# A change to a kernel

A Trainium2 kernel in raw Bass. Each change is traced through the code before it is run; then its result is given, and at the end why.

## The inputs

From the reference program:

~~~python
kernel_name = 'mk_gnn_resnorm_d4_gnn_r16_0c8bf1'
~~~

The reference program's inputs, by name, type and shape:

~~~text
x: float32 [6250, 256]
src: int32 [106250]
dst: int32 [106250]
edge_weight: float32 [106250]
L0_gnn_weight: float32 [256, 256]
L0_gnn_attn_l: float32 [4, 64]
L0_gnn_attn_r: float32 [4, 64]
L1_gnn_W: float32 [256, 256]
L2_gnn_W1: float32 [256, 256]
L2_gnn_b1: float32 [256]
L2_gnn_W2: float32 [256, 256]
L2_gnn_b2: float32 [256]
L3_gnn_W: float32 [256, 256]
~~~

## The kernel

This version passes the check below. Parts that the changes do not touch are left out, as marked.

~~~python
from contextlib import ExitStack
import concourse.bass as bass
from concourse import mybir
F32 = mybir.dt.float32
F32R = mybir.dt.float32r
BF16 = mybir.dt.bfloat16
I32 = mybir.dt.int32
U32 = mybir.dt.uint32
ALU = mybir.AluOpType
ACT = mybir.ActivationFunctionType
AX = mybir.AxisListType
N, D, E = 6250, 256, 106250
P = 128
NBK = 49
# ... lines 15 to 23 left out
ND = {2: 21, 3: 22}
NB0 = {p: NBK - n for p, n in ND.items()}
DN0 = {2: 0, 3: ND[2] * 7, 4: (ND[2] + ND[3]) * 7}
# ... lines 27 to 29 left out
GB1 = [b for b in range(NBK) if b not in D1]
G1 = {b: n for n, b in enumerate(GB1)}
PW = {b: i for i, b in enumerate([*range(NBW, NBK), *D1])}
NC1 = 13
PERM, FIRST_PAIR, LAST_PAIR = 9, 6, 6
# ... lines 35 to 41 stand in the diff
GB = 13
GROUPS = [0, 7, 14, 21, 28, 35, 42, 46, 49]
NGRP = len(GROUPS) - 1
GROUP_OF = [sum(b >= g for g in GROUPS[1:]) for b in range(NBK)]
DB = 7
# ... lines 47 to 63 left out
NAW, NR = 4, 3
# ... lines 65 to 74 left out
    def wait_ge(self, sem, value):
        if value > self.past.get(sem, 0):
            self.past[sem] = value
            self.e.wait_ge(sem, value)
# ... lines 79 to 82 left out
def by_due(steps):
    return sorted(steps, key=lambda x: x[0])
def follow_first(groups, blocks_before):
# ... lines 86 to 124 left out
    return by_due(V_), by_due(S_), by_due(T_)
# ... lines 126 to 129 left out
def follow_late():
# ... lines 131 to 167 left out
    for _, g in waiting:
# ... lines 169 to 177 left out
    return by_due(V_), by_due(S_), by_due(T_)
BUILD0 = [("tops",), ("cellhot", 0), ("pieces",), ("pick", 0), ("pick2", 0), ("pack", 0), ("full", 0), ("over", 0), ("less", 0), ("slots", 0), ("load", 0),
          *(("place", 0, c) for c in range(NC))]
FIRST = [follow_first([g], 0) for g in range(EARLY)] + [follow_late()]
def first_early():
    out = [[] for _ in range(NBK)]
# ... lines 184 to 194 left out
def first_order():
# ... lines 196 to 205 left out
    for _, (kind, b, *_) in FIRST[EARLY][2]:
# ... lines 207 to 212 left out
def chunks_of(p):
    return (len(GB1) if p == 1 else NB0[p]) * NC
def dense_of(p, k):
    return min(ND[p] * NBK, LEAD[p] + k * (ND[p] * NBK - LEAD[p]) // (chunks_of(p) - SLACK[p]))
def early_units(p, k):
    return min(AHEAD[3], TAIL * max(0, k + 1 - (chunks_of(2) - SLACK[2]))) if p == 2 else 0
# ... lines 219 to 223 left out
def pace():
    work = [17.9 if b >= NBW else 14.4 if b in D1 else 11.5 for b in BORDER]
    scale = (chunks_of(1) - FIRST_PAIR - LAST_PAIR) / sum(work)
# ... lines 227 to 244 left out
    done = [(NC * (b + 1), b) for b in range(chunks_of(p) // NC)]
    for i in range(NBK - chunks_of(p) // NC):
        done.append((min(k for k in range(chunks_of(p) + 1) if dense_of(p, k) >= NBK * (i + 1)), NB0[p] + i))
    return sorted(done)
ORDER = {0: list(range(NBK)), **{p: [b for _, b in complete(p)] for p in (1, 2, 3)}}
PLACE = {p: {b: i for i, b in enumerate(order)} for p, order in ORDER.items()}
# ... lines 251 to 367 left out
BUILD = build_steps()
# ... lines 369 to 413 left out
def general(nc, ctx, a, out, XS, TAB, settled):
    sb = lambda n, s, d=F32: ctx.enter_context(nc.sbuf_tensor(n, s, d))
# ... lines 416 to 439 left out
    pe0, n_ = {}, 2
# ... lines 441 to 444 left out
    loads = 3 * 3 + 1 + 4 + 2
# ... lines 446 to 448 left out
    def vector(e):
        n = [0]
        def done(ins, name=None):
            ins.then_inc(s_gv, 1)
            n[0] += 1
            if name is not None:
                at[name] = n[0]
# ... lines 456 to 459 left out
        for s_, v in settled():
# ... lines 461 to 468 left out
        e.wait_ge(s_gd, 16 * loads)
# ... lines 470 to 560 left out
    def tensor(e):
# ... lines 562 to 565 left out
        e.wait_ge(s_gd, 16 * loads)
# ... lines 567 to 618 left out
    def sync(e):
        def dma(dst, src, s_):
            e.dma_start(dst, src).then_inc(s_, 16)
        e.wait_ge(s_gv, at["begin"])
        for t_, n_ in ((gki[0], "dst"), (gki[1], "src"), (gw, "edge_weight")):
            dma(t_[0:112, :], a[n_][0:112 * EC].rearrange("(p c) -> p c", c=EC), s_gd)
            dma(t_[112:127, :], a[n_][112 * EC:127 * EC].rearrange("(p c) -> p c", c=EC), s_gd)
            dma(t_[127:128, 0:ETAIL], a[n_][127 * EC:E].rearrange("(p c) -> p c", p=1), s_gd)
        dma(GX[:, :, :].rearrange("p b d -> p (b d)"), XS, s_gd)
        for t_, n_ in zip(gW, ("L1_gnn_W", "L2_gnn_W1", "L2_gnn_W2", "L3_gnn_W")):
            dma(t_[:, :, :], a[n_].rearrange("(t p) d -> p t d", p=P), s_gd)
        for t_, n_ in zip(gb, ("L2_gnn_b1", "L2_gnn_b2")):
            dma(t_[:, :], a[n_].rearrange("(o d) -> o d", o=1).to_broadcast([P, D]), s_gd)
        for q in (1, 2, 3, 4):
            dma(TAB[q][0:1, :], gz[0:1, 0:D], s_gz)
        for q in (1, 2, 3, 4):
            for b in range(NBK):
                e.wait_ge(s_gv, at["tab", q, b])
                dma(TAB[q][1 + b * P:1 + b * P + rows_of(b), :], GA[0:rows_of(b), b, :], s_gs)
        for b in range(NBK):
            e.wait_ge(s_gv, at["norm", 4, b])
            dma(out[b * P:b * P + rows_of(b), :], GX[0:rows_of(b), b, :], s_go)
        e.wait_ge(s_go, NBK * 16)
    return vector, scalar, tensor, gpsimd, sync
def program(nc, a, out):
# ... lines 644 to 649 left out
    with ExitStack() as ctx:
# ... lines 651 to 656 left out
        def tiles(stack):
            return lambda n, s, d=F32: stack.enter_context(nc.sbuf_tensor(n, s, d))
        whole = ExitStack()
        sb = tiles(whole)
# ... lines 661 to 665 left out
        d1, d2, d3 = (sb(f"d{i}", [P, NBK]) for i in range(3))
# ... lines 667 to 670 left out
        half = lambda t_, i: t_[:, (i % 2) * D:(i % 2 + 1) * D]
# ... lines 672 to 674 left out
        last = ExitStack()
        sb = tiles(last)
        HH = sb("HH", [P, 2, NBK, D], F32R)
        cr = [sb(f"cr{i}", [P, PB_, 512], F32R) for i in range(2)]
        br = [sb(f"br{i}", [P, PB_, 512], BF16) for i in range(3)]
        last.close()
        passes = ExitStack()
        sb = tiles(passes)
        H = sb("H", [P, NBK, D])
# ... lines 684 to 689 stand in the diff
        win = sb("win", [P, 3, HC * P], I32)
        fst, rowi = sb("fst", [P, 2], I32), sb("rowi", [P, 1], U32)
        fstf, row98, o98, part, thr = (sb(n_, [P, 1]) for n_ in ("fstf", "row98", "o98", "part", "thr"))
        irep16 = sb("irep16", [P, 16, 6], BF16)
        dhb = [sb(f"dhb{i}", [P, 3 * DB, 16, 6], BF16) for i in range(2)]
# ... lines 695 to 710 left out
        early.close()
        late = ExitStack()
        sb = tiles(late)
# ... lines 714 to 717 left out
        late.close()
        sb = tiles(passes)
# ... lines 720 to 728 left out
        S = sb("S", [P, HC, P], BF16)
        soh = [sb(f"soh{i}", [P, CB, D], BF16) for i in range(NB)]
        doh = [sb(f"doh{i}", [P, P, CB], BF16) for i in range(NB)]
        atp = [sb(f"atp{i}", [P, 512], BF16) for i in range(4)]
        wdoh = [sb(f"wdoh{i}", [P, 3, P, CB], BF16) for i in range(NB)]
        awp = [sb(f"awp{i}", [P, 512]) for i in range(3)]
        atf = [sb(f"atf{i}", [P, 512]) for i in range(2)]
        cf = [sb(f"cf{i}", [P, 512]) for i in range(2)]
# ... lines 737 to 747 stand in the diff
        clf = [sb(f"clf{i}", [P, NPOS]) for i in range(2)]
        clw = [sb(f"clw{i}", [P, NPOS]) for i in range(2)]
        payw = sb("payw", [P, len(PW), 3, NC], BF16)
        cell = sb("cell", [P, NBK, NC], BF16)
        lowerb, onesb, identb = (sb(n_, [P, P], BF16) for n_ in ("lowerb", "onesb", "identb"))
        prefix = sb("prefix", [P, NC * NPOS], BF16)
        prefixT = sb("prefixT", [P, NC * NMP], BF16)
        celltop, owntop = sb("celltop", [P, NMP], BF16), sb("owntop", [P, 2 * NMP], BF16)
# ... lines 756 to 761 stand in the diff
        onehots = ExitStack()
        M = [tiles(onehots)(f"M{i}", [P, P]) for i in range(NM)] + M_more
        onehots.close()
        Mr = [sb(f"Mr{i}", [P, P], F32R) for i in range(NM)]
        idx = sb("idx", [P, NBK, NC], U32)
        dlo, wD = sb("dlo", [P, NBK, NC]), sb("wD", [P, NBK, NC])
        iot, ident, ones = sb("iot", [P, P]), sb("ident", [P, P]), sb("ones", [P, P])
        pid = sb("pid", [P, 1])
        base128 = sb("base128", [P, NBK])
        W0 = sb("W0", [P, 2, 264])
# ... lines 772 to 778 stand in the diff
        R = [sb(f"R{i}", [P, 2 * D], F32R) for i in range(NR - 1)]
        turned2 = ExitStack()
        xT += [tiles(turned2)(f"xT{i}", [P, 2, P]) for i in range(NX // 2, NX)]
        turned2.close()
        R.append(sb(f"R{NR - 1}", [P, 2 * D], F32R))
        fourth = ExitStack()
        sb = tiles(fourth)
        key4, idx4 = sb("key4", [P, NMP, 2, SELF + 1]), sb("idx4", [P, NMP, 2, NCOL + NOWN], U32)
        degrees_ = ExitStack()
        sb = tiles(degrees_)
# ... lines 789 to 791 left out
        degrees_.close()
        sb = tiles(fourth)
# ... lines 794 to 796 left out
        fourth.close()
        sb = tiles(passes)
# ... lines 799 to 813 left out
        heads = lambda t_: t_.rearrange("p (h d) -> p h d", h=4)
# ... lines 815 to 818 left out
        s_io, s_tr, s_xt, s_pj, s_ev = sem("s_io"), sem("s_tr"), sem("s_xt"), sem("s_pj"), sem("s_ev")
        s_mm, s_nt, s_st, s_wn, s_tot = sem("s_mm"), sem("s_nt"), sem("s_st"), sem("s_wn"), sem("s_tot")
# ... lines 821 to 829 left out
        s_la = [sem(f"s_la{i}") for i in range(NAW)]
        s_t2 = [sem(f"s_t2{i}") for i in range(2)]
# ... lines 832 to 836 left out
        s_g4 = [sem(f"s_g4{i}") for i in range(NG4)]
# ... lines 838 to 840 left out
        L = {n: sem(f"l_{n}") for n in ("w0", "dst0", "dst1", "row", "atl", "atr", "sN", "sNt", "dN", "dNt", "src", "win",
                                        "W1", "W2", "W3", "W4", "b1", "b2")}
# ... lines 843 to 845 left out
        MOFF = {1: 0, 2: chunks_of(1), 3: chunks_of(1) + chunks_of(2), 4: chunks_of(1) + chunks_of(2) + chunks_of(3)}
        block_of = lambda p, k: GB1[k // NC] if p == 1 else k // NC
        def pass_gather(p, k):
            return 2 * NBK + MOFF[p] + k
# ... lines 850 to 853 left out
        def project_at(p, i):
            return NBK + (p - 1) * NBK + i
        def project_of(p, b):
            return PRODUCT0["table", b] if p == 1 else project_at(p, PLACE[p - 1][b])
# ... lines 858 to 866 left out
        def slot_free(w, n):
# ... lines 868 to 870 left out
            elif m < MOFF[2]:
                w.wait_ge(s_mm, m + 1)
# ... lines 873 to 917 left out
        def rows_in(p):
            return H if p == 2 else H4
# ... lines 920 to 936 left out
        PIECE0 = [sum(PB_ * len(blocks_of(g)) for g, _ in PIECES[:j]) for j in range(len(PIECES) + 1)]
# ... lines 938 to 941 left out
        def closings():
# ... lines 943 to 948 left out
            return by_due(out)
        CLOSE4 = closings()
        CLOSED4 = {s_: at_ for at_, s_ in CLOSE4}
        FINISH4 = [(at_, g) for at_, g in by_due([(max(CLOSED4[s_] for s_ in blocks_of(g)) + 3, g) for g in range(NSG)])]
        NORMAL4 = by_due([(at_ + 6 + 2 * i, s_) for at_, g in FINISH4 for i, s_ in enumerate(blocks_of(g))])
        ORDER4 = [s_ for _, s_ in NORMAL4]
        def vector(e):
            w = Lane(e)
            n = [0]
            def done(ins, name=None):
                ins.then_inc(s_v, 1)
                n[0] += 1
                if name is not None:
                    at[name] = n[0]
                return n[0]
# ... lines 964 to 986 left out
            for s_ in ("sN", "sNt", "dN", "dNt"):
                w.wait_ge(L[s_], 16)
# ... lines 989 to 995 left out
            w.wait_ge(L["dst0"], 16)
            w.wait_ge(L["dst1"], 16)
# ... lines 998 to 1010 left out
            w.wait_ge(L["w0"], 16)
            w.wait_ge(L["atl"], 16)
            w.wait_ge(L["atr"], 16)
# ... lines 1014 to 1056 left out
            w.wait_ge(L["row"], 16)
# ... lines 1058 to 1065 left out
            def soft(g, i):
# ... lines 1067 to 1069 left out
                bc = lambda t_: t_[:, s7].unsqueeze(2).to_broadcast([P, n7, 4])
# ... lines 1071 to 1084 left out
                else:
                    done(e.tensor_tensor(B_, A_, bc(amx), ALU.mult), ("soft", g, 5))
            def norm0(g, i):
# ... lines 1088 to 1091 left out
                elif i < 5:
                    w.wait_ge(s_sq, g + 1)
                    newton(("rstd", 0, g), i - 1, rstd[:, sg, 0], q2[:, sg, 0], [t_[:, sg, 0] for t_ in rq])
# ... lines 1095 to 1105 left out
            def first(step):
# ... lines 1107 to 1111 left out
                elif kind == "mul":
                    after(("soft", min(GROUP_OF[b], EARLY), 5))
                    done(e.tensor_tensor(heads(H[:, b, :]), heads(H[:, b, :]),
                                         alb[:, b, :].unsqueeze(2).to_broadcast([P, 4, 64]), ALU.mult), ("mul", b))
# ... lines 1116 to 1120 left out
                elif kind == "sum":
                    w.wait_ge(l_x[b // 6], 16)
                    after(("mix", b))
                    done(e.tensor_tensor(heads(X[:, b, :]), heads(X[:, b, :]),
                                         hb[b % 3][:, 0:64].unsqueeze(1).to_broadcast([P, 4, 64]), ALU.add), ("sum", 0, b))
                else:
                    statistics(0, kind, b)
            def early_group(g, part):
                for _, step in FIRST[g][0][(slice(0, 3), slice(3, -5), slice(-5, None))[part]]:
# ... lines 1130 to 1132 left out
            w.wait_ge(L["win"], 3 * 16)
            done(e.tensor_copy(KD.bitcast(F32), KD), "KD")
            done(e.tensor_copy(KS.bitcast(F32), KS), "KS")
            spread = lambda t_, c0, c1: t_[:, :, :].rearrange("p b (h c) -> p c h b", h=2)[:, c0:c1, :, :]
            q = 0
            for t_, c in ((dlo, 0), (idx, 1), (wD, 2)):
                for c0, c1 in ((0, 5), (5, HC)):
                    w.wait_ge(s_wn, q + 1)
                    src_ = (PH, PR)[q % 2][:, 0:(c1 - c0) * 98].rearrange("p (c h b) -> p c h b", h=2, b=NBK)
                    if c == 0:
                        done(e.tensor_tensor(spread(t_, c0, c1), src_, base128[:, :].unsqueeze(1).unsqueeze(1)
                                             .to_broadcast([P, c1 - c0, 2, NBK]), ALU.subtract), ("wn", q))
                    else:
                        done(e.tensor_copy(spread(t_, c0, c1), src_), ("wn", q))
                    q += 1
            early_group(0, 2)
            flat = lambda t_: t_[:, :, :].rearrange("p b c -> p (b c)")
# ... lines 1150 to 1178 left out
            def digit_hots(r):
                key = lambda t_, m_: (t_[:, DB * r:DB * (r + 1), :].rearrange("p b (g i) -> p (b g) i", i=6).unsqueeze(2)
                                      .to_broadcast([P, 3 * DB, m_, 6]))
                rep = lambda m_: irep16[:, 0:m_, :].unsqueeze(1).to_broadcast([P, 3 * DB, m_, 6])
# ... lines 1183 to 1185 left out
            def digit_sums(r):
# ... lines 1187 to 1189 left out
                done(e.tensor_tensor(m6[0:96, :, :], (PC, PR)[r % 2][0:96, 0:DB * 48].rearrange("p (b n) -> p b n", n=48),
                                     mask6[0:96, :, :].rearrange("p a i -> p (a i)").unsqueeze(1).to_broadcast([96, DB, 48]),
# ... lines 1192 to 1213 left out
            for i in range(4):
                newton("d1n", i, d1[:, :], degI[:, :], [t_[:, :] for t_ in rt])
# ... lines 1216 to 1224 left out
            for _, step in FIRST[EARLY][0][:16]:
                first(step)
            early_group(4, 2)
            for _, step in FIRST[EARLY][0][16:]:
                first(step)
            def sums_there(b):
                if b in D1:
                    w.wait_ge(s_u1, NC1 * (D1.index(b) + 1))
                else:
                    w.wait_ge(s_mm, NC * (G1[b] + 1))
            def sums(p, b):
# ... lines 1236 to 1238 left out
                if b < NB0[p]:
                    w.wait_ge(s_mm, MOFF[p] + NC * (b + 1))
                    return PA[b % 2][:, 0:D]
                w.wait_ge(s_dn, DN0[p] + (b - NB0[p] + 1) * 7)
                return PB[(b - NB0[p]) % 2][:, 0:D]
            def follow(p, step):
# ... lines 1245 to 1248 left out
                hbi = hb[i % 3][:, :]
                sl = slice(b, b + 1)
# ... lines 1251 to 1255 left out
                elif kind == "wmask":
# ... lines 1257 to 1260 left out
                    done(e.tensor_scalar(dk[:, sl], weights, 1.0, 0.0, ALU.add, ALU.is_gt), ("dk", b))
# ... lines 1262 to 1265 left out
                elif kind == "own":
                    w.wait_ge(L["b1" if p == 2 else "b2"], 16)
                    rows_there(w, p, b)
                    if i < 3:
                        w.wait_ge(s_tr, turn_at(p + 1, 0))
                    elif p == 2:
# ... lines 1272 to 1278 stand in the diff
                    done(e.scalar_tensor_tensor(out=hbi, in0=sums(p, b), scalar=d2[:, sl], in1=hbi,
                                                op0=ALU.mult, op1=ALU.add), ("bias", b) if p == 3 else ("sum", 2, b))
                elif kind == "rest":
                    after(("sum", 2, b) if p == 2 else ("bias", b))
                    done(e.scalar_tensor_tensor(out=hbi, in0=PA[b % 2][:, D:2 * D], scalar=d2[:, sl], in1=hbi,
                                                op0=ALU.mult, op1=ALU.add), ("rest", p, b))
                elif kind == "sum" and p == 3:
                    after(("rest", 3, b) if b < NB0[3] else ("bias", b))
                    done(e.scalar_tensor_tensor(out=X[:, b, :], in0=hbi, scalar=0.0, in1=X[:, b, :],
                                                op0=ALU.max, op1=ALU.add), ("sum", 3, b))
                elif kind == "sum":
                    w.wait_ge(s_xs, 16 * NGRP)
                    done(e.scalar_tensor_tensor(out=X[:, b, :], in0=sums(p, b), scalar=d1[:, sl], in1=X[:, b, :],
# ... lines 1292 to 1297 left out
                elif kind.startswith("newton"):
                    w.wait_ge(s_sq, NGRP + (0 if p == 1 else NBK) + i + 1)
                    newton(("rstd", p, b), int(kind[6:]), rstd[:, b, 0:wide2], q2[:, b, 0:wide2], [t_[:, b, 0:wide2] for t_ in rq])
                elif kind == "nmr":
                    after((("rstd", p, b), 3))
                    done(e.scalar_tensor_tensor(out=nmr[:, sl], in0=mv[:, b, 0:1], scalar=-1.0, in1=rstd[:, b, 0:1],
                                                op0=ALU.mult, op1=ALU.mult), ("nmr", p, b))
                else:
                    done(e.tensor_tensor(d2[:, sl], rstd[:, b, 1:2], dk[:, sl], ALU.mult), ("d2", b))
            def onehot(p, k):
                m = MOFF[p] + k
                b, c = block_of(p, k), k % NC
                w.wait_ge(s_mm, m - (NM1 if p == 1 else NM) + 1)
# ... lines 1311 to 1315 left out
                if p > 1:
                    slot, _ = gather_of(pass_gather(p, k))
                    both = R[m % NR]
                    w.wait_ge(s_rw, m - MOFF[2] + 1)
                    done(e.scalar_tensor_tensor(out=both[:, D:2 * D], in0=G[slot][:, 0:D], scalar=wD[:, b, c:c + 1],
                                                in1=both[:, 0:D].bitcast(F32), op0=ALU.mult, op1=ALU.subtract), ("low", m))
            def degrees(i):
# ... lines 1323 to 1325 left out
                for q in range(0, g, 2):
                    g2 = min(2, g - q)
                    done(e.tensor_tensor(column_pair(B, q)[:, :, 0:g2], irep2[:, :, 0:g2],
                                         lof[:, c0 + q:c0 + q + g2].unsqueeze(1).to_broadcast([P, P, g2]), ALU.is_equal))
                g2 = 2 - g % 2
                done(e.tensor_tensor(high_pairs(B, g, g2), irep2[:, 0:NBK, 0:g2].unsqueeze(1).to_broadcast([P, g // g2, NBK, g2]),
                                     hi[:, c0:c0 + g].rearrange("p (q g) -> p q g", g=g2).unsqueeze(2).to_broadcast([P, g // g2, NBK, g2]),
                                     ALU.is_equal), ("degS", i))
            twos = lambda t_: t_.rearrange("p c (t v) -> p c t v", v=2)
            def merge(i):
                part_ = lambda q: merging[:, 300 * q:300 * q + 300]
                full = lambda q: part_(q).rearrange("p (g b) -> p g b", b=NBK + 1)
                there, row, mine, t_, both = (full(q) for q in range(5))
# ... lines 1339 to 1354 left out
                elif i == 1:
                    done(e.tensor_copy(key4[:, :, :, SELF], pid[:, :].unsqueeze(2).to_broadcast([P, NMP, 2])))
                    done(e.scalar_tensor_tensor(out=row[:, :, 0:NBK], in0=dst_[:, :, 0:NBK], scalar=-1.0,
                                                in1=base128[:, :].unsqueeze(1).to_broadcast([P, NMP, NBK]), op0=ALU.add, op1=ALU.add))
                    done(e.scalar_tensor_tensor(out=okey, in0=odst, scalar=-1.0, in1=base128[:, MB0:MB1].unsqueeze(2).to_broadcast([P, 2 * NMP, 2]),
# ... lines 1360 to 1365 left out
                elif x == 1:
                    done(e.scalar_tensor_tensor(out=t_, in0=src_, scalar=float(1 - P * h), in1=mine, op0=ALU.add, op1=ALU.mult))
                    done(e.scalar_tensor_tensor(out=okey, in0=osrc, scalar=float(1 - P * h), in1=omine, op0=ALU.add, op1=ALU.mult))
                elif x == 2:
                    done(e.scalar_tensor_tensor(out=key4[:, :, h, 0:NCOL], in0=t_[:, :, 0:NBK + 1:2], scalar=-1.0, in1=t_[:, :, 1:NBK + 1:2],
                                                op0=ALU.add, op1=ALU.add))
                    done(e.tensor_scalar(own4(key4, h), own6(okey), -1.0, None, ALU.add))
                elif x == 3:
                    done(e.tensor_tensor(t_, row, mine, ALU.mult))
                    done(e.tensor_tensor(both[:, :, 0:NCOL], mine[:, :, 0:NBK + 1:2], mine[:, :, 1:NBK + 1:2], ALU.max))
                elif x == 4:
                    done(e.tensor_tensor(idx4[:, :, h, 0:NCOL], t_[:, :, 0:NBK + 1:2], t_[:, :, 1:NBK + 1:2], ALU.add))
# ... lines 1378 to 1382 left out
            def behind_(step):
# ... lines 1384 to 1394 left out
                if kind == "tops":
# ... lines 1396 to 1407 left out
                    done(e.tensor_tensor(top[:, owns, :], cell[:, owns, :], owntop[:, :].unsqueeze(2).to_broadcast([P, 2 * NMP, NC]),
# ... lines 1409 to 1420 left out
                elif kind == "pieces":
# ... lines 1422 to 1436 left out
                elif kind == "cellhot":
# ... lines 1438 to 1442 left out
                    if i >= 2:
                        w.wait_ge(s_rk, i - 1)
                        w.wait_ge(s_rk2, i - 1)
                        after(("load", i - 2))
                    w.wait_ge(s_du, i + 1)
                    done(e.tensor_tensor(twos(O_[:, :, :]), twos(celltab[:, own, :].unsqueeze(1).to_broadcast([P, NC, NPOS])),
                                         celld[j][:, :, :].unsqueeze(2).to_broadcast([P, NC, NPOS // 2, 2]), ALU.is_equal))
                    done(e.tensor_tensor(twos(OT[j][:, :, :]), twos(celltop[:, :].unsqueeze(1).to_broadcast([P, NC, NMP])),
                                         topd[j][:, :, :].unsqueeze(2).to_broadcast([P, NC, NMP // 2, 2]), ALU.is_equal), ("cellhot", i))
# ... lines 1452 to 1485 left out
                elif kind == "load":
# ... lines 1487 to 1489 left out
                    for q in range(q_):
                        done(e.tensor_tensor(twos(OHP[:, :, q, :]), payd[j][:, :, q, :].unsqueeze(2).to_broadcast([P, NC, NPOS // 2, 2]),
                                             twos(OH[j][:, :, :]), ALU.mult), ("load", i))
# ... lines 1493 to 1497 left out
                elif kind == "pairhot":
                    n_ = BATCH0[i] + step[2]
                    j0, g = BATCHES[n_][1][0], len(BATCHES[n_][1])
                    value = lambda q, m_: clb[j][:, q, j0:j0 + g].unsqueeze(1).to_broadcast([P, m_, g])
# ... lines 1502 to 1514 left out
                    if b >= NBW:
                        after(("doh", n_))
                        done(e.tensor_tensor(wdoh[n_ % NB][:, 0:2, :, 0:g], doh[n_ % NB][:, :, 0:g].unsqueeze(1).to_broadcast([P, 2, P, g]),
                                             clb[j][:, 2:4, j0:j0 + g].unsqueeze(2).to_broadcast([P, 2, P, g]), ALU.mult), ("weighted", n_))
# ... lines 1519 to 1527 left out
                elif kind == "split":
                    w.wait_ge(L["src"], 3 * 16)
# ... lines 1530 to 1545 left out
                elif kind == "dinv" and b == 1:
                    w.wait_ge(s_sq3, 1)
                    for i in range(4):
                        newton("d3n", i, d3[:, :], degS[:, :], [t_[:, :] for t_ in rs])
# ... lines 1550 to 1566 left out
            def aggregate(p):
# ... lines 1568 to 1570 left out
                end, ahead = chunks_of(p), HOT_AHEAD if p == 1 else 1
# ... lines 1572 to 1587 left out
            for k, step in HEAD_STEPS[0]:
                if k >= chunks_of(3):
# ... lines 1590 to 1595 left out
            def close(s):
                ps = bank4(s)
                if s in DENSE4:
                    g = s // 4
                    w.wait_ge(s_e4, NHEAD)
                    w.wait_ge(s_p4, PIECES.index((g, PB_ - 1)) + 1 if g else 0)
                else:
                    w.wait_ge(s_m4, max(u for u, x in enumerate(USES4) if MB0 + x[1] == s) + 1)
                done(e.scalar_tensor_tensor(out=X[:, s, :], in0=ps[:, 0:D], scalar=d3[:, s:s + 1], in1=X[:, s, :],
                                            op0=ALU.mult, op1=ALU.add))
                w.wait_ge(s_v, n[0])
                done(e.scalar_tensor_tensor(out=X[:, s, :], in0=ps[:, D:2 * D], scalar=d3[:, s:s + 1], in1=X[:, s, :],
                                            op0=ALU.mult, op1=ALU.add), ("sum", 4, s))
# ... lines 1609 to 1616 left out
            def roots(f):
# ... lines 1618 to 1620 left out
                for i in range(4):
                    newton(("rstd", 4, g), i, rstd[:, s_, 0], q2[:, s_, 0], [t_[:, s_, 0] for t_ in rq])
# ... lines 1623 to 1628 left out
                done(e.tensor_scalar(Mr4[u % NM4][:, :], iot4[:, :], key4[:, s_ // 2, s_ % 2, c:c + 1], None, ALU.is_equal), ("M4", u))
# ... lines 1630 to 1633 left out
            def last_pass():
                steps = [(PIECE0[j - 1] + 0.8 if j else -2.0, cast, j) for j in range(0, len(PIECES), 2)]
                steps += [(at_, close, s_) for at_, s_ in CLOSE4]
                steps += [(at_ + 0.2, measure, s_) for at_, s_ in CLOSE4]
                steps += [(at_, finish, f) for f, (at_, _) in enumerate(FINISH4)]
                steps += [(at_ + 2, roots, f) for f, (at_, _) in enumerate(FINISH4)]
                steps += [(use_at(u - NM4) + 1.0, hot4, u) for u in range(len(USES4))]
                steps += [(use_at(LAST_USE4[n_ - NR4] if n_ >= NR4 else n_ - 8) + 2.0, low4, n_) for n_ in range(len(CHUNKS4))]
                for _, do, x in by_due(steps):
                    do(x)
# ... lines 1644 to 1648 left out
        def scalar(e):
            w = Lane(e)
            def dma(dst, src, s_):
                e.dma_start(dst, src).then_inc(s_, 16)
            dma(W0[:, :, 0:D], a["L0_gnn_weight"].rearrange("(t p) d -> p t d", p=P), L["w0"])
            dma(atl[:, :], a["L0_gnn_attn_l"].rearrange("(o h) d -> o (h d)", o=1).to_broadcast([P, D]), L["atl"])
# ... lines 1655 to 1662 stand in the diff
                    w.wait_ge(s_pj, project_with(i - places(i)) + 1)
                e.copy(xT_of(i)[:, :, :].rearrange("p t n -> p (t n)"), turns(i)[:, 0:D]).then_inc(s_xt, 1)
            def rows(b):
                w.wait_ge(s_pj, PRODUCT0["rows", b] + 1)
                e.copy(H[:, b, :], PB[b % 2][:, 0:D])
                e.copy(alb[:, b, :], PB[b % 2][:, D:D + 4]).then_inc(s_ev, 1)
            def table(p, b):
                i = PLACE[p - 1][b]
                w.wait_ge(s_pj, project_of(p, b) + 1)
# ... lines 1672 to 1678 left out
                elif p == 2:
                    w.wait_ge(s_v, at["d2", b])
                    if i >= 2:
                        w.wait_ge(s_t2[i % 2], 16 * (i // 2))
                    rows_, d_ = tst[:, i % 2, :], d2
                elif p == 3:
                    built(w)
                    w.wait_ge(s_v, at["bad4"] if KEYS_AT <= b < NB0[2] or b >= NBK - 6 else 0)
                    rows_, d_ = H4[:, b, :], d2
                else:
                    w.wait_ge(s_v, max(at["d3"], at["own", 2, b]))
                    w.wait_ge(s_dn, DN0[3])
                    rows_, d_ = H[:, b, :], d3
                e.activation(rows_, projected(p, b)[:, 0:D], ACT.Copy, scale=d_[:, b:b + 1]).then_inc(s_ev, 1)
                if p == 4:
                    w.wait_ge(s_ev, project_at(p, i) + 1)
                    w.wait_ge(s_t4[i % 4], 16 * (i // 4))
                    dma(TAB[4][b * P:b * P + rows_of(b), :], H[0:rows_of(b), b, :], s_t4[i % 4])
# ... lines 1697 to 1720 left out
            def follow(p, step):
                kind, b = step
                if kind == "relu":
                    w.wait_ge(s_v, at["rest", 2, b] if b < NB0[2] else at["sum", 2, b])
                    hbi = hb[PLACE[2][b] % 3][:, :]
                    e.activation(hbi, hbi, ACT.Relu).then_inc(s_hid, 1)
# ... lines 1727 to 1752 left out
            def weight_columns(i):
                w.wait_ge(s_v, at["wn", 5])
                w.wait_ge(s_mm, COLUMNS[i][-1] - NG + 1)
                for ks in runs_of(COLUMNS[i]):
                    slot, _ = gather_of(pass_gather(1, ks[0]))
# ... lines 1758 to 1760 left out
            def weighted_rows(p, k):
                m = MOFF[p] + k
                slot, arrived = gather_of(pass_gather(p, k))
                w.wait_ge(s_g[slot], arrived)
                w.wait_ge(s_mm, m - NR + 1)
                if m < MOFF[2] + NR:
                    w.wait_ge(s_pj, project_at(2, NBK))
                e.activation(R[m % NR][:, 0:D], G[slot][:, 0:D], ACT.Copy, scale=wD[:, k // NC, k % NC:k % NC + 1]).then_inc(s_rw, 1)
            def high(q):
                b = HEAD_BLOCKS[q]
                w.wait_ge(s_dn, DN0[4])
# ... lines 1772 to 1774 left out
            def behind_(step):
                if step[0] == "high":
                    high(step[1])
                elif step[0] == "dup":
                    i, b = step[1], BORDER[step[1]]
                    w.wait_ge(s_v, max(at["load", i - 2] if i >= 2 else 0, at["cells"], at["pay1"], at["piece2"] if b in PW else 0))
                    e.copy(celld[i % 2][:, :, :], cell[:, b, :].unsqueeze(2).to_broadcast([P, NC, 2]))
                    e.copy(topd[i % 2][:, :, :], top[:, b, :].unsqueeze(2).to_broadcast([P, NC, 2]))
                    if b in PW:
                        e.copy(payd[i % 2][:, :, 2:5, :], payw[:, PW[b], :, :].rearrange("p q c -> p c q").unsqueeze(3).to_broadcast([P, NC, 3, 2]))
                    e.copy(payd[i % 2][:, :, 0:2, :], pay2[:, b, :, :].rearrange("p q c -> p c q").unsqueeze(3).to_broadcast([P, NC, 2, 2])).then_inc(s_du, 1)
# ... lines 1786 to 1877 left out
            w.wait_ge(s_pj, PRODUCT0["rows", NBK - 1] + 1)
# ... lines 1879 to 1897 left out
            def rows4_(n_):
                w.wait_ge(s_g4[n_ % NG4], 16 * (n_ // NG4 + 1))
                w.wait_ge(s_m4, LAST_USE4[n_ - NR4] + 1 if n_ >= NR4 else 0)
                if n_ < NR4:
                    w.wait_ge(s_mm, MOFF[4])
# ... lines 1903 to 1915 left out
        def tensor(e):
            w = Lane(e)
            def turn(i, src):
# ... lines 1919 to 1921 left out
                if i == turn_at(3, 0):
                    w.wait_ge(s_ev, project_at(2, NBK))
# ... lines 1924 to 1926 left out
            def first_rows(b):
# ... lines 1928 to 1936 left out
                e.matmul(ps[:, D:D + 4], xs[:, 1, :], W0[:, 1, D + 4:D + 8], start=False, stop=True).then_inc(s_pj, 1)
            def multiply(p, b, Wt):
# ... lines 1939 to 1949 left out
                e.matmul(ps, xt[:, 1, :], Wt[:, 1, 0:D], start=False, stop=True).then_inc(s_pj, 1)
            def windows(q):
                src_ = (KD.bitcast(F32), KS.bitcast(F32), KW)[q // 2]
                if q == 0:
                    w.wait_ge(L["win"], 3 * 16)
# ... lines 1955 to 1977 left out
            def follow(p, step):
# ... lines 1979 to 1985 left out
                else:
                    if p < 3:
                        w.wait_ge(L[WS[p + 1]], 16)
# ... lines 1989 to 2015 left out
            def behind_(step):
# ... lines 2017 to 2056 left out
                elif kind == "permute":
                    c = step[2]
                    q_ = 5 if b in PW else 2
                    w.wait_ge(s_v, max(at["place", i, c], at["load", i]))
# ... lines 2061 to 2126 left out
            def unit(p, u):
# ... lines 2128 to 2141 left out
                w.wait_ge(s_la[n_ % NAW], 16 * (n_ // NAW + 1))
# ... lines 2143 to 2157 left out
            def aggregate(p):
                other = behind(p, 2)
                end = chunks_of(p)
                for k in range(end):
# ... lines 2162 to 2176 left out
                    if c == 0 and b < 2 and p == 2:
                        w.wait_ge(s_ev, project_at(2, NBK))
# ... lines 2179 to 2184 left out
                    if p == 1:
                        w.wait_ge(s_wc, 1 + next(i for i, ks in enumerate(COLUMNS) if k in ks))
                        w.wait_ge(s_g[slot], arrived)
                        e.matmul(ps, M[m % NM1][:, :], G[slot][:, 0:D + 1], start=c == 0, stop=c == NC - 1).then_inc(s_mm, 1)
                    else:
                        e.matmul(ps, Mr[m % NM][:, :], R[m % NR][:, :], start=c == 0, stop=c == NC - 1).then_inc(s_mm, 1)
# ... lines 2191 to 2194 left out
                if p < 3:
                    for u in range(early_units(p, end - 1), AHEAD[p + 1]):
# ... lines 2197 to 2202 left out
            for _, step in FIRST[EARLY][2]:
# ... lines 2204 to 2207 left out
            w.wait_ge(L["W4"], 16)
# ... lines 2209 to 2245 left out
            with e.Else():
                w.wait_ge(s_v, at["all"])
                w.wait_ge(s_ev, project_at(4, NBK))
# ... lines 2249 to 2255 left out
        def gpsimd(e):
            w = Lane(e)
            io = lambda t_, pat, base=0, cm=0: e.iota(t_, pat, base=base, channel_multiplier=cm,
# ... lines 2259 to 2265 left out
            def rows(i):
                slot, _ = gather_of(i)
# ... lines 2268 to 2272 left out
            for b in range(NBK):
                if b == ROW_AT:
                    w.wait_ge(s_v, at["rowi"])
                    e.indirect_dma_start(keyi[0:98, :], None, a["dst"].rearrange("(n o) -> n o", o=1),
                                         bass.IndirectOffsetOnAxis(ap=rowi[0:98, 0:1], axis=0)).then_inc(L["row"], 16)
                if b == WINDOW_AT:
                    w.wait_ge(s_v, at["sti"])
                    for t_, n_ in ((KD, "dst"), (KS, "src"), (KW, "edge_weight")):
                        e.indirect_dma_start(t_, None, a[n_].rearrange("(n o) -> n o", o=1),
                                             bass.IndirectOffsetOnAxis(ap=sti[0:98, 0:1], axis=0)).then_inc(L["win"], 16)
# ... lines 2283 to 2285 left out
            ct = lambda t_, pat, base: e.iota(t_, pat, base=base, channel_multiplier=0,
# ... lines 2287 to 2299 left out
            def aggregate(p):
                if p == 1:
                    w.wait_ge(s_tb1, NBK * 16)
                else:
                    stored = s_t2 if p == 2 else s_t3
                    w.wait_ge(stored[0], 16 * ((NBK + 1) // 2))
                    w.wait_ge(stored[1], 16 * (NBK // 2))
                for k in range(chunks_of(p)):
                    slot, _ = gather_of(pass_gather(p, k))
# ... lines 2309 to 2328 left out
        def sync(e):
            w = Lane(e)
            def dma(dst, src, s_):
                e.dma_start(dst, src).then_inc(s_, 16)
            w.wait_ge(s_v, at["z_nodes"])
            for i, (n_, s_) in enumerate((("dst", "dN"), ("src", "sN"))):
                dma(nodes[0:48, i, :], a[n_][0:48 * P].rearrange("(b p) -> b p", p=P), L[s_])
                dma(nodes[48:49, i, 0:LAST], a[n_][48 * P:N].rearrange("(o p) -> o p", o=1), L[s_ + "t"])
            dma(fst[0:127, :], a["dst"][0:127 * EC].rearrange("(p c) -> p c", c=EC)[:, 0:2], L["dst0"])
            dma(fst[127:128, :], a["dst"][127 * EC:127 * EC + 2].rearrange("(p c) -> p c", p=1), L["dst1"])
            w.wait_ge(s_v, at["z_x"])
            for i in range(8):
                dma(X[:, 6 * i:6 * i + 6, :], a["x"][6 * i * P:(6 * i + 6) * P, :].rearrange("(b p) d -> p b d", p=P), l_x[i])
            dma(X[0:LAST, 48, :], a["x"][48 * P:N, :], l_x[8])
            def store(p, b):
                r, i = rows_of(b), PLACE[p - 1][b]
                w.wait_ge(s_ev, project_of(p, b) + 1)
                if p == 1:
                    w.wait_ge(s_sc, min(b + 1, NRAW))
                    dma(TAB[p][b * P:b * P + r, :], H[0:r, b, :], s_tb1)
                elif p == 2:
                    dma(TAB[p][b * P:b * P + r, :], tst[0:r, i % 2, :], s_t2[i % 2])
                else:
                    dma(TAB[p][b * P:b * P + r, :], H4[0:r, b, :], s_t3[i % 2])
            def keep(kind, i, m_):
# ... lines 2354 to 2356 left out
                if kind == "keep":
                    if m_ == 0:
                        dma(AT0[:, b * 512:(b + 1) * 512], atf[i % 2][:, :], s_af[i % 2])
                        return
                    n_ = i * (NKEPT - 1) + KEPT.index(m_) - 1
                    dma(AT[m_, :, b * 512:b * 512 + wid], atp[n_ % 4][:, 0:wid], s_ap[n_ % 4])
                else:
                    n_ = weighed_before(i) * NSG + m_
                    dma(AW[b - NBW, :, m_ * 512:m_ * 512 + wid], awp[n_ % 3][:, 0:wid], s_wp[n_ % 3])
            def load(p, n_):
                i = DN0[p] + n_
                w.wait_ge(s_dn, i - NAW + 1)
# ... lines 2369 to 2375 stand in the diff
                w.wait_ge(s_v, at["pad"])
# ... lines 2377 to 2382 stand in the diff
            def stores(p):
                return [(d + 1, (store, p + 1, s_[1])) for d, s_ in FOLLOW[p][1] if s_[0] == "table"]
            for b in range(NBK):
                store(1, b)
                if b + 1 in GROUPS:
                    g = GROUP_OF[b]
                    dma(XS[:, GROUPS[g] * D:GROUPS[g + 1] * D], X[:, group(g), :].rearrange("p b d -> p (b d)"), s_xs)
            blocks_in = lambda r: range(7 * r, min(7 * r + 7, NBK - 1)) if r < 7 else [NBK - 1]
            def rows_back(r, table):
                if r < 7:
                    n_ = len(blocks_in(r))
                    dma(H[:, 7 * r:7 * r + n_, :], table[7 * r * P:(7 * r + n_) * P, :].rearrange("(b p) d -> p b d", p=P), s_h3[r])
                else:
                    dma(H[0:LAST, NBK - 1, :], table[(NBK - 1) * P:N, :], s_h3[r])
            def reload2(r):
                i = max(PLACE[1][b] for b in blocks_in(r))
                w.wait_ge(s_u1, NC1 * len(D1))
                w.wait_ge(s_tb1, 16 * NBK)
                w.wait_ge(s_t2[0], 16 * (i // 2 + 1))
                w.wait_ge(s_t2[1], 16 * ((i + 1) // 2))
                rows_back(r, TAB[2])
            stored = {s_[2]: d for d, s_ in stores(1)}
# ... lines 2405 to 2419 stand in the diff
                counts, loaded, _ = head_place(n)
                dma(cr[counts][:, part[0]:part[-1] + 1, :].bitcast(F32),
                    AT0[:, (b0 + part[0]) * 512:(b0 + part[-1] + 1) * 512].rearrange("p (b c) -> p b c", c=512), loaded)
            w.wait_ge(s_dn, DN0[4])
            for n in range(NHEAD - 4):
# ... lines 2425 to 2429 left out
            with e.Else():
                w.wait_ge(s_v, at["all"])
                w.wait_ge(s_ev, project_at(4, NBK))
# ... lines 2433 to 2435 left out
                def load_piece(j):
# ... lines 2437 to 2440 left out
                    dma(br[j % 3][:, :, 0:wide(g)],
                        AT[g, :, b0 * 512:(b0 + PB_) * 512].rearrange("p (b c) -> p b c", c=512)[:, :, 0:wide(g)], s_ld[j % 3])
                def store_block(s):
                    r = rows_of(s)
                    w.wait_ge(*normalized(4, s))
                    dma(out[s * P:s * P + r, :], X[0:r, s, :], s_out)
                steps = [(PIECE0[j - 4] + 8.0 if j >= 4 else j - 8.0, load_piece, j) for j in range(len(PIECES))]
                steps += [(at_ + 24, store_block, s_) for at_, s_ in NORMAL4]
                for _, do, x in by_due(steps):
                    do(x)
                e.wait_ge(s_out, NBK * 16)
        passes.close()
        whole.close()
        def settled():
            return [(s_v, at["all"]), (s_ev, project_at(4, NBK)), (s_nm, 3 * NBK - len(SHARED)), (s_ng, len(SHARED)), (s_mm, MOFF[4]), (s_dn, DN0[4]),
                    (s_xt, turn_at(4, NBK)), (s_tb1, 16 * NBK), (s_t2[0], 16 * ((NBK + 1) // 2)), (s_t2[1], 16 * (NBK // 2)), (s_t3[0], 16 * ((NBK + 1) // 2)),
# ... lines 2457 to 2464 left out
def kernel(**inputs):
# ... lines 2466 to 2469 left out
    arrays, args = {}, {}
    for name, v in inputs.items():
        v = np.ascontiguousarray(v)
        arrays[f"in_{name}"] = v
        args[name] = nc.dram_tensor(f"in_{name}", v.shape, mybir.dt.from_np(v.dtype), kind="ExternalInput").ap()
    out = nc.dram_tensor("out_0", (N, D), F32, kind="ExternalOutput").ap()
    program(nc, args, out)
    r = run(nc, [arrays], core_ids=[0])
    return r.results[0]["out_0"]
~~~

## The check

Each version is built for the chip and then run in the instruction-level simulator with its race detector on. The run must end, and the outputs must be finite and agree with the reference within bounds. A version can fail by a data race, a semaphore race, a deadlock, NaN or inf, wrong values, a read of memory that it has not written, or a refusal by the build. The simulator fills memory that was never written with NaN and refuses most reads of bytes that still belong to an earlier tile. The race detector takes semaphore waits and drains, with what follows from them, as order. Queue order serves between TensorE's matmuls and transposes, except in the row-tile case below; on another engine it does not order a compute instruction's write after an earlier compute instruction's read, whatever the distance. It also counts as data races, when nothing orders them, two engines on one PSUM bank and 32-partition quadrant, reads included; two matmuls from different row tiles of one tiling mode into one bank and quadrant; and two Pool instructions in which different Q7 cores both read or both write the same 16 partitions, the cores being counted from each operand's start partition. A wait on an engine's compute instruction covers its earlier compute instructions. Most reads of SBUF or PSUM bytes last written under another tensor's name are refused, padding included.

## Change 1, to the kernel above

~~~diff
--- before.py
+++ after.py
@@ -35,7 +35,7 @@
 NM1, HOT_AHEAD = 7, 4
 CB, NB = 2, 4
 NBT = (NPOS + CB - 1) // CB
-AHEAD, LEAD, SLACK = {2: 6, 3: 26}, {2: 28, 3: 40}, {2: 10, 3: 24}
+AHEAD, LEAD, SLACK = {2: 6, 3: 26}, {2: 28, 3: 49}, {2: 10, 3: 24}
 TAIL = 2
 EPS = 1e-5
 NG, NM, NX = 7, 4, 4
@@ -684,6 +684,7 @@
         rows4 = ExitStack()
         sb = tiles(rows4)
         H4 = sb("H4", [P, NBK, D])
+        aw = [sb(f"aw{i}", [P, 7, P]) for i in range(NAW)]
         rows4.close()
         early = ExitStack()
         sb = tiles(early)
@@ -737,11 +738,6 @@
         cellsG = sb("cellsG", [P, 2, NMP, NBK + 1], BF16)
         ownG = sb("ownG", [P, 2, 2 * NMP, 2], BF16)
         pay2 = sb("pay2", [P, NBK, 2, NC], BF16)
-        pieces = ExitStack()
-        sb = tiles(pieces)
-        aw = [sb(f"aw{i}", [P, 7, P]) for i in range(NAW)]
-        pieces.close()
-        sb = tiles(passes)
         slots, most = sb("slots", [P, NC]), sb("most", [P, NC])
         top, topA = sb("top", [P, NBK, NC], BF16), sb("topA", [P, NBK, NC], BF16)
         clb = [sb(f"clb{i}", [P, 5, NPOS], BF16) for i in range(2)]
@@ -756,6 +752,7 @@
         counted = [sb(f"counted{i}", [P, len(TG) + 1], BF16) for i in range(2)]
         fill2 = sb("fill2", [P, FILL_C])
         M_more = [sb(f"M{i}", [P, P]) for i in range(NM, NM1)]
+        behind_pieces = sb("behind_pieces", [P, 136])
         W2 = sb("Wt1", [P, 2, D])
         Gs = sb("Gs", [P, NG, D + 1])
         G = [Gs[:, i, :] for i in range(NG)]
@@ -772,7 +769,7 @@
         W3 = sb("Wt2", [P, 2, D])
         tst = sb("tst", [P, 2, D])
         W4, W4r = W0, tst
-        b1, b2 = (sb(f"bc{i}", [P, D]) for i in range(2))
+        b1, b2 = sb("bc0", [P, D]), tst[:, 0, :]
         hb = [sb(f"hb{i}", [P, D]) for i in range(3)]
         atl, atr, wtmp = hb
         xT = [sb(f"xT{i}", [P, 2, P]) for i in range(NX // 2)]
@@ -1272,7 +1269,7 @@
                         w.wait_ge(s_tr, turn_at(3, i - 2))
                     else:
                         after(("sum", 3, ORDER[3][i - 3]))
-                    done(e.scalar_tensor_tensor(out=hbi, in0=rows_in(p)[:, b, :], scalar=d2[:, sl], in1=(b1 if p == 2 else b2)[:, :],
+                    done(e.scalar_tensor_tensor(out=hbi, in0=rows_in(p)[:, b, :], scalar=d2[:, sl], in1=(b1[:, :] if p == 2 else b2),
                                                 op0=ALU.mult, op1=ALU.add), ("own", p, b))
                 elif kind == "bias" or kind == "sum" and p == 2:
                     after(("own", p, b))
@@ -1655,8 +1652,7 @@
             dma(atr[:, :], a["L0_gnn_attn_r"].rearrange("(o h) d -> o (h d)", o=1).to_broadcast([P, D]), L["atr"])
             for t_, n_, s_ in ((W1, "L1_gnn_W", "W1"), (W2, "L2_gnn_W1", "W2"), (W3, "L2_gnn_W2", "W3"), (W4r, "L3_gnn_W", "W4")):
                 dma(t_[:, :, :], a[n_].rearrange("(t p) d -> p t d", p=P), L[s_])
-            for t_, n_, s_ in ((b1, "L2_gnn_b1", "b1"), (b2, "L2_gnn_b2", "b2")):
-                dma(t_[:, :], a[n_].rearrange("(o d) -> o d", o=1).to_broadcast([P, D]), L[s_])
+            dma(b1[:, :], a["L2_gnn_b1"].rearrange("(o d) -> o d", o=1).to_broadcast([P, D]), L["b1"])
             def turned(i):
                 w.wait_ge(s_tr, i + 1)
                 if i >= places(i):
@@ -2369,7 +2365,7 @@
                 if i == 0:
                     built(w)
                 if i == NAW - 1:
-                    w.wait_ge(s_pj, project_at(2, NBK))
+                    w.wait_ge(s_mm, MOFF[2])
                 dma(aw[i % NAW][:, :, :].rearrange("p s d -> p (s d)"),
                     AW[NB0[p] - NBW + n_ // 7, :, (n_ % 7) * 7 * P:(n_ % 7 + 1) * 7 * P], s_la[i % NAW])
             def sources():
@@ -2377,6 +2373,10 @@
                 dma(keyS[0:112, :], a["src"][0:112 * EC].rearrange("(p c) -> p c", c=EC), L["src"])
                 dma(keyS[112:127, :], a["src"][112 * EC:127 * EC].rearrange("(p c) -> p c", c=EC), L["src"])
                 dma(keyS[127:128, 0:ETAIL], a["src"][127 * EC:E].rearrange("(p c) -> p c", p=1), L["src"])
+            def second_bias():
+                w.wait_ge(s_t2[0], 16 * ((NBK + 1) // 2))
+                w.wait_ge(s_t2[1], 16 * (NBK // 2))
+                dma(b2, a["L2_gnn_b2"].rearrange("(o d) -> o d", o=1).to_broadcast([P, D]), L["b2"])
             def loads(p):
                 free = lambda u: min(k for k in range(chunks_of(p) + 1) if dense_of(p, k) >= u)
                 return [(free(max(0, 7 * (n_ - NAW + 1))), (load, p, n_)) for n_ in range(ND[p] * 7)]
@@ -2405,15 +2405,15 @@
             free = UNITS1[-1][-1] + 4
             reload_at = [max(free + r * (chunks_of(1) - free) // 6, *(stored[b] + 4 for b in blocks_in(r))) for r in range(6)]
             for _, (do, *args) in by_due(stores(1) + [(d + 1, (keep, *s_)) for d, s_ in BUILD[1] if s_[0] in ("keep", "keepw")]
-                                         + [(BUILD[1][-1][0] + 2, s_) for _, s_ in loads(2)[:NAW - 1]]
+                                         + [(BUILD[1][-1][0] + 2 if n_ < NAW - 1 else chunks_of(1), s_) for n_, (_, s_) in enumerate(loads(2)[:NAW])]
                                          + [(reload_at[r], (reload2, r)) for r in range(6)]):
                 do(*args)
             reload2(6)
             reload2(7)
-            at_once = [(min(k for k in range(chunks_of(2) + 1) if k == chunks_of(2) or dense_of(2, k) >= 7 * (DN0[3] + n_ - NAW + 1)) + 1, (load, 3, n_)) for n_ in range(NAW)]
-            for _, (do, *args) in by_due(loads(2)[NAW - 1:] + [(6, (sources,))] + stores(2) + [(min(d, chunks_of(2) - 1), s_) for d, s_ in at_once]):
+            at_once = [(min(k for k in range(chunks_of(2) + 1) if k == chunks_of(2) or dense_of(2, k) >= 7 * (DN0[3] + n_ - NAW + 1)) + 1, (load, 3, n_)) for n_ in range(7)]
+            for _, (do, *args) in by_due(loads(2)[NAW:] + [(6, (sources,)), (10, (second_bias,))] + stores(2) + [(min(d, chunks_of(2) - 1), s_) for d, s_ in at_once]):
                 do(*args)
-            for _, (do, *args) in loads(3)[NAW:]:
+            for _, (do, *args) in loads(3)[7:]:
                 do(*args)
             def load_head(n):
                 b0, part = HEAD[n // 2] * PB_, HEAD_PARTS[n % 2]
~~~

### Trace

1. The diff, hunk by hunk.
 - `LEAD[3]` goes from 40 to 49. It feeds `dense_of(3, k)`, so `ORDER[3]`, `PLACE[3]` and the pass 3 schedule.
 - `aw` (4 tiles of 7*128*4 = 3584 B, 14336 B in all) moves from the `pieces` overlay after `pay2` to directly behind `H4` in `rows4`.
 - `behind_pieces`, 136 floats (544 B), is added before `W2`.
 - `b2` becomes `tst[:, 0, :]`, and the `own` step takes it as an AP.
 - The early load of `b2` on ACT goes. `second_bias` on SP replaces it.
 - The wait for `aw[3]` changes from `s_pj` to `s_mm, MOFF[2]`.
 - `load(2, 3)` moves into the pass 1 list, and seven loads of pass 3 instead of four go into the pass 2 list.

2. Layout. `H` is 49*256*4 = 50176 B and `H4` the same, so `aw` covers 50176 to 64512 counted from the start of `H4`. After `rows4`, `early` and `late` close, the tiles on the left-out lines 720 to 728 begin at that same start, and `S`, `soh`, `doh` and the rest follow them. Some sizes are on left-out lines (720 to 728, `NPOS`, `FILL_C`), so the start of `W2` cannot be summed. The old `aw[3]` waited for all projections of pass 2, which fits its tail lying in `W2`. The new wait names the pass 1 matmuls, which fits a tail lying over `M_more` and the pad. This is an inference, not a byte sum.

3. Who still uses the bytes under `aw[0..2]`? Their loads come after `built(w)` at `i == 0`, at key `BUILD[1][-1][0] + 2`. The tiles near the new start are `pay2`, `slots`, `top` and `clb`, all build data. `pay2` is read by ACT in `dup`, which increments `s_du`; `cellhot` waits on `s_du` and later steps depend on it, so completion of the build covers the read. The merge step of pass 2 may read `cellsG` and `ownG`. From `part_` being 300 wide with 50 per group, `NMP` is 6, so they are 1200 B and 96 B, and they stand before `pay2`. Rows 43 to 48 of `H4` (44032 to 50176) wait for `bad4`, which places such data below the new `aw`. That suspicion closes as far as the printed lines reach.

4. `aw[3]`: could a pass 1 matmul still read `M_more`? Pass 1 uses `M[m % NM1]` and passes 2 and 3 use `Mr`. The wait `s_mm >= MOFF[2]` covers every pass 1 matmul, and each of those waited for its one-hot from the Vector engine, so writers are covered as well.

5. Can that wait block SP in a cycle? `load(2, 3)` has key `chunks_of(1)`. Stores with `d + 1 <= chunks_of(1)` sort before it, ties included, since they stand first in the stable sort. Stores behind it belong to table steps with `d >= chunks_of(1)`, after the chunk loop. ACT's `table(2, b)` waits on `s_t2`, but those late tables are not needed by the last pass 1 matmul, which takes `G` and `M`. The matmuls reach `MOFF[2]`, then the remaining stores go. The end-of-pass units are `range(0, 6)`, all in load 0, already issued. Pass 2 at k = 0 runs up to 28 units, loads 0 to 3, now all issued. No cycle follows.

6. Loads of pass 3. `DN0[3]` is 147. `load(3, n_)` waits `s_dn >= 144 + n_`. For n_ = 0 to 3 this is 144 to 147, within pass 2's 147 groups. For n_ = 4, 5, 6 it is 148, 149, 150, so 7, 14 and 21 units of pass 3 must be finished. `early_units(2, k)` gives 2 per chunk over the last ten, so 20 at the last chunk, and `range(20, 26)` after the loop gives 26. Unit 20 belongs to load 2, issued before. So 150 is reached.

7. Does PE need a store that stands behind `load(3, 6)`? Its key is `chunks_of(2) - 1`, so late table 3 stores stand behind it. `table(3, b)` writes `H4[:, b, :]` directly and waits for no store. Ahead of the `flag` branch, only GpSimd's `aggregate(3)` waits on `s_t3`. PE's remaining follow steps and units 20 to 25 use transposes, `W3` and `aw`, none of them gathered rows. The stores are delayed, not lost.

8. Pass 3 start. `dense_of(3, 0)` is 49, so units 26 to 48 run at k = 0; unit 48 is in load 6, issued. Load 7 waits for `s_dn >= 151`, 28 units, reached at k = 0, and it comes from `loads(3)[7:]`, so none is skipped or doubled. `complete(3)` now gives key 0 for block `NB0[3]`. Its `own` waits `s_tr >= turn_at(4, 0)`, earlier transposes only; its `sum` waits for seven groups, which PE finishes with its lead units. The ordering of units against one-hots is on left-out lines; no printed line makes these units need a later Vector step. ACT's table 4 waits for `d3`; its place stands on left-out lines, and the first due time moves only a few chunks earlier.

9. `b2` in `tst`. Even `i` from 0 to 48 gives 25 stores on `s_t2[0]`, and `second_bias` waits 16*25 = 400; odd gives 24, wait 384. The Trainium skill's DMA page says the full increment means all data has landed, so the stores' reads are over. ACT holds one store in flight per slot through `16 * (i // 2)`, so the counts are not mixed. The ACT writes precede the stores through `s_ev`.

10. Who writes `tst` later? `W4r` was loaded and consumed before table 2 used the tile. Table 3 goes to `H4` and table 4 to `H`. The Vector engine waits `L["b2"] >= 16` before `own` of pass 3, and only one DMA increments it. `tst[:, 0, :]` is `[P, 256]` fp32 in SBUF, the shape of the old operand, legal for `scalar_tensor_tensor`. The `b2` branch drops its index properly.

11. Last-pass overlay. `HH` is 100352 B, exactly `H` plus `H4`, so `cr[0]` starts where `aw` starts. The printed `load_head` loop follows `w.wait_ge(s_dn, DN0[4])`, after every read of `aw`. `br` loads stand in the `Else` branch after `at["all"]`, so shifted tiles such as `tst` are no longer read. The 544 B pad less the 1024 B of `b2` leaves tiles behind `b1` 480 B lower, so the total does not grow.

12. Forecast: no certain fault is found. The riskiest access is the DMA into `aw[3]` over pass 1 tiles, closed by `w.wait_ge(s_mm, MOFF[2])`, with the 544 B pad keeping it off `W2`. The remaining doubt is the unseen sizes and the key 0 block of pass 3. The version is expected to pass.

Verdict before the run: it passes the check (chance of passing: 77 in 100).

### Result

The version passed the check.

## Why change 1 passed

A near version failed with a data race:

~~~text
RaceCondition: Single-core race (core 0)
WRITE(aw3) without proper synchronization with prior op READ(M4) which is PE instruction #8293, but this WRITE is only synchronized with PE instructions through #8289. The current op is SDMA packets on HWDGE queue of SP (qSPDynamicHW) engines 0,1,2,3,4,5,6,7,8,9,10,11,12,13,14,15 (#905 on engine 0).
Prior Instruction I-44436 :  PE Matmult wait:S[s_g4]>=2080 out=[dt.float32@PS0_set:[[512, 128], [1, 257]]] in=[dt.float32@Gs_set+1028:[[1799, 128], [1, 257]], dt.float32@M4_set:[[128, 128], [1, 128]]] start_tensor_calc=False stop_tensor_calc=True tile_size=(128, 128) tile_position=(0, 0)  update:S[s_mm]++1
[cut]
~~~

From that version to this one:

~~~diff
--- before.py
+++ after.py
@@ -2365,4 +2365,6 @@
                 if i == 0:
                     built(w)
+                if i == NAW - 1:
+                    w.wait_ge(s_mm, MOFF[2])
                 dma(aw[i % NAW][:, :, :].rearrange("p s d -> p (s d)"),
                     AW[NB0[p] - NBW + n_ // 7, :, (n_ % 7) * 7 * P:(n_ % 7 + 1) * 7 * P], s_la[i % NAW])
@@ -2404,5 +2406,5 @@
             reload_at = [max(free + r * (chunks_of(1) - free) // 6, *(stored[b] + 4 for b in blocks_in(r))) for r in range(6)]
             for _, (do, *args) in by_due(stores(1) + [(d + 1, (keep, *s_)) for d, s_ in BUILD[1] if s_[0] in ("keep", "keepw")]
-                                         + [(BUILD[1][-1][0] + 2, s_) for _, s_ in loads(2)[:NAW]]
+                                         + [(BUILD[1][-1][0] + 2 if n_ < NAW - 1 else chunks_of(1), s_) for n_, (_, s_) in enumerate(loads(2)[:NAW])]
                                          + [(reload_at[r], (reload2, r)) for r in range(6)]):
                 do(*args)
~~~

The tightest place is `aw[3]`, the last of the four `aw` tiles that moved directly behind `H4`, over tiles that belong to earlier phases. Its first load is a DMA from SP. `built(w)`, whose body is left out, does not cover all the pass 1 matmuls, as the message shows; they go on reading `M[m % NM1]`, whose last three tiles are `M_more`.

The near version issued all of `loads(2)[:NAW]` at `BUILD[1][-1][0] + 2`, with `built(w)` and no wait for the end of pass 1. Its message names WRITE(aw3) against READ(M4) by PE instruction #8293, with order only through #8289. M4 is in `M_more`, and the matmul updates `s_mm`.

This version adds `w.wait_ge(s_mm, MOFF[2])` for `i == NAW - 1`, where `MOFF[2]` is `chunks_of(1)`, so every pass 1 matmul is complete before the write. It also moves that load to key `chunks_of(1)`, so SP does not stop on the wait ahead of the pass 1 stores with earlier keys.

The deciding rule comes from the check and the message: a write over bytes with another engine's earlier read needs a semaphore order that covers that read.

`b2` in `tst[:, 0, :]` is kept right by the waits for 400 and 384 on `s_t2`. The Trainium skill's DMA page says the full increment means the data has landed.

On a chip. No chip run of this version is shown, and a pass in the simulator leaves that open.

The trace in hindsight. The forecast was right. Step 4 decided it: it named `M_more` under `aw[3]` and closed the read with `s_mm >= MOFF[2]`; step 5 argued that the wait closes no cycle through SP, and the run ended. One detail of step 8 is false by the printed code: in pass 3 the wait for seven groups stands in the `bias` step, which calls `sums(p, b)`, and `sum` only follows `bias`. The conclusion does not change.

Recounted: `aw` is 14336 B, `DN0[3]` is 147, loads 4 to 6 wait for 148 to 150, and 26 early units cover 21.

Step 2 inferred the overlap; the message confirms M4 under aw3. Step 3's list of tiles under `aw[0..2]` is a guess from neighbours, step 8 leaned on left-out lines for units and table 4, and step 10 for the use of `W4r`. The pass shows no fault at these places in the simulator, but it does not confirm the list of tiles. Step 9 did not ask whether `second_bias` can block SP; all of `stores(1)` is issued before it.

To carry over. When a DMA buffer is moved over tiles of an earlier phase, find the last reader of each overlapped tile and check that the waits ahead of the first load cover that read, directly or through later steps that depend on it. Then check that nothing this reader needs stands behind the wait on the issuing queue.
